# A change to a kernel

A Trainium2 kernel in Tile. Each change is traced through the code before it is run; then its result is given, and at the end why.

## The inputs

From the reference program:

~~~python
kernel_name = 'mk_adaln_d1_jaxref_r4_99c1df'
~~~

The reference program's inputs, by name, type and shape:

~~~text
L0_attn_u: float32 [16, 1024, 256]
L0_attn_log_A: float32 [256]
L0_attn_W_B: float32 [256, 256]
L0_attn_b_B: float32 [256]
L0_attn_W_C: float32 [256, 256]
L0_attn_b_C: float32 [256]
L0_attn_W_D: float32 [256, 256]
L0_attn_b_D: float32 [256]
L0_attn_log_dt: float32 [1]
L0_ffn_W_fc: float32 [1024, 256]
L0_ffn_W_proj: float32 [256, 1024]
L0_c: float32 [16, 256]
L0_wmod: float32 [256, 1536]
~~~

## The kernel

This version passes the check below.

~~~python
from contextlib import ExitStack
import numpy as np
import concourse.bass as bass
import concourse.tile as tile
from concourse import mybir
from concourse._compat import with_exitstack
from concourse.masks import make_identity
F32 = mybir.dt.float32
F32R = mybir.dt.float32r
AF = mybir.ActivationFunctionType
ALU = mybir.AluOpType
PSUM = bass.MemoryType.PSUM
P = 128
D = 256
KD = D // P
FF = 1024
KF = FF // P
NB = 16
T = 1024
TT = 512
SUB = TT // P
TILES = NB * T // TT
EPS = 1e-5
HIDB = 4
OB = 4
BETA, THRESHOLD, STEPS = 0.9, 1.0, 5
def spikes(y):
    one, mem, count = np.float32(THRESHOLD), np.float32(0), 0
    for _ in range(STEPS):
        reset = np.float32(mem - one > 0)
        mem = np.float32(np.float32(np.float32(BETA) * mem) + y) - reset * one
        count += int(mem - one > 0)
    return count
def spike_levels():
    levels = []
    for k in range(1, STEPS + 1):
        lo, hi = 0, int(np.float32(4.0).view(np.int32))
        while hi - lo > 1:
            mid = (lo + hi) // 2
            if spikes(np.int32(mid).view(np.float32)) < k:
                lo = mid
            else:
                hi = mid
        levels.append(float(np.int32(lo).view(np.float32)))
    return levels
class InOrder:
    def __init__(self, tc, engine):
        self.tc, self.engine = tc, engine
    def __getattr__(self, name):
        issue = getattr(self.engine, name)
        def issue_in_order(*args, **kwargs):
            return self.tc.keep_in_program_order(issue(*args, **kwargs))
        return issue_in_order
@with_exitstack
def adaln_kernel(ctx: ExitStack, tc: tile.TileContext, x, xq, w_bT, w_cT, w_dT, w_fcT, w_projT, cols,
                 wmod, out):
    nc = tc.nc
    V, S, PE, G, Q = (InOrder(tc, e) for e in (nc.vector, nc.scalar, nc.tensor, nc.gpsimd, nc.sync))
    levels = spike_levels()
    const = ctx.enter_context(tc.tile_pool(name="const", bufs=1))
    dram = ctx.enter_context(tc.tile_pool(name="dram", bufs=1, space=bass.MemoryType.DRAM))
    io = ctx.enter_context(tc.tile_pool(name="io", bufs=2))
    work = ctx.enter_context(tc.tile_pool(name="work", bufs=2))
    small = ctx.enter_context(tc.tile_pool(name="small", bufs=4))
    ps_f = ctx.enter_context(tc.tile_pool(name="ps_f", bufs=4, space=PSUM))
    ps_y = ctx.enter_context(tc.tile_pool(name="ps_y", bufs=2, space=PSUM))
    ps_p = ctx.enter_context(tc.tile_pool(name="ps_p", bufs=2, space=PSUM))
    def split(hi, lo, src, E=V):
        S.activation(hi, src, AF.Copy)
        E.tensor_tensor(lo, src, hi.bitcast(F32), ALU.subtract)
    xts, xqs = {}, {}
    def load(t):
        if t >= TILES:
            return
        xts[t] = io.tile([P, KD, TT], F32, tag="x", name=f"x_{t}", bufs=2)
        Q.dma_start(out=xts[t], in_=x[t])
    def load_q(t):
        if t >= TILES:
            return
        xqs[t] = io.tile([P, SUB, D], F32, tag="xq", name=f"xq_{t}", bufs=2)
        Q.dma_start(out=xqs[t], in_=xq[t])
    col = const.tile([P, KD * NB + 4 * KD + 1], F32, name="col")
    Q.dma_start(out=col, in_=cols)
    xqs[0] = io.tile([P, SUB, D], F32, tag="xq", name="xq_0", bufs=2)
    for s in (slice(0, 2), slice(2, 4)):
        Q.dma_start(out=xqs[0][:, s], in_=xq[0][:, s])
    cs = col[:, 0:KD * NB].rearrange("p (k b) -> p k b", k=KD)
    la, bb, bc, bd = (col[:, KD * (NB + n):KD * (NB + n + 1)] for n in range(4))
    ldt = col[:, KD * (NB + 4):]
    wm1 = work.tile([P, KD, 3 * D], F32, tag="hid", name="wm1", bufs=HIDB)
    wm2 = work.tile([P, KD, 3 * D], F32, tag="hid", name="wm2", bufs=HIDB)
    wm_v = wmod.rearrange("(k p) n -> p k n", p=P)
    Q.dma_start(out=wm1[:, :, D:2 * D], in_=wm_v[:, :, D:2 * D])
    fb, fcm, fd = (work.tile([P, KD, D], F32, tag="relu", name=n, bufs=3) for n in ("fb", "fc", "fd"))
    Q.dma_start(out=fb, in_=w_bT.rearrange("(k p) n -> p k n", p=P))
    Q.dma_start(out=wm1[:, :, 0:D], in_=wm_v[:, :, 0:D])
    Q.dma_start(out=fd, in_=w_dT.rearrange("(k p) n -> p k n", p=P))
    Q.dma_start(out=wm1[:, :, 2 * D:], in_=wm_v[:, :, 2 * D:3 * D])
    Q.dma_start(out=fcm, in_=w_cT.rearrange("(k p) n -> p k n", p=P))
    load_q(1)
    load(0)
    Q.dma_start(out=wm2, in_=wm_v[:, :, 3 * D:])
    ff = work.tile([P, KD, FF], F32, tag="hid", name="ff", bufs=HIDB)
    Q.dma_start(out=ff, in_=w_fcT.rearrange("(k p) n -> p k n", p=P))
    load_q(2)
    load(1)
    fp = work.tile([P, KF, D], F32, tag="hid", name="fp", bufs=HIDB)
    Q.dma_start(out=fp, in_=w_projT.rearrange("(k p) n -> p k n", p=P))
    load_q(3)
    ident = const.tile([P, P], F32, name="ident")
    make_identity(nc, ident)
    wb = const.tile([P, 2, KD, D], F32R, name="wb")
    wc = const.tile([P, 2, KD, D], F32R, name="wc")
    wd = const.tile([P, 2, KD, D], F32R, name="wd")
    wf = const.tile([P, 2, KD, FF], F32R, name="wf")
    wp = const.tile([P, 2, KF, D], F32R, name="wp")
    bias_b = const.tile([P, KD, NB], F32, name="bias_b")
    bias_f = const.tile([P, KF, NB], F32, name="bias_f")
    s1 = const.tile([P, KD, NB], F32, name="s1")
    s2 = const.tile([P, KD, NB], F32, name="s2")
    sa = const.tile([P, KD, NB], F32, name="sa")
    sb = const.tile([P, KD, NB], F32, name="sb")
    ga = const.tile([P, KD, NB], F32, name="ga")
    gac = const.tile([P, KD, NB], F32, name="gac")
    gb = const.tile([P, KD, NB], F32, name="gb")
    sil = const.tile([P, KD, NB], F32, name="sil")
    edt = const.tile([P, 1], F32, name="edt")
    ea = const.tile([P, KD], F32, name="ea")
    z = const.tile([P, KD], F32, name="z")
    abar = const.tile([P, KD], F32, name="abar")
    def silu_c():
        S.activation(sil, cs, AF.Exp, scale=-1.0)
        S.activation(edt, ldt, AF.Exp)
        S.activation(ea, la, AF.Exp)
        V.tensor_scalar(sil, sil, 1.0, None, ALU.add)
        V.reciprocal(sil, sil)
        V.tensor_tensor(sil, sil, cs, ALU.mult)
    def decay_steps():
        yield V.tensor_scalar(z, ea, edt, -1.0, ALU.mult, ALU.mult)
        yield V.tensor_scalar(z, z, -104.0, 1.0 / 256, ALU.max, ALU.mult)
        factor, r = 1.0, z
        for n in range(9, 1, -1):
            factor *= n
            yield V.scalar_tensor_tensor(abar, r, factor, z, ALU.add, ALU.mult)
            r = abar
        yield V.tensor_scalar(abar, abar, 1.0 / factor, None, ALU.mult)
        for _ in range(8):
            yield V.scalar_tensor_tensor(abar, abar, 2.0, abar, ALU.add, ALU.mult)
        yield V.tensor_scalar(abar, abar, 1.0, None, ALU.add)
    steps = decay_steps()
    def decay(n):
        for _ in range(n):
            next(steps, None)
    def columns(wm, which, name):
        ps = ps_f.tile([P, KD, NB], F32, tag="ps_f", name=f"ps_{name}")
        for m in range(KD):
            at = which * D + m * P
            for k in range(KD):
                PE.matmul(ps[:, m], lhsT=wm[:, k, at:at + P], rhs=sil[:, k], start=k == 0, stop=k == KD - 1)
        return ps
    def clipped(ps, dst, up, factor):
        S.activation(up, ps, AF.Abs)
        V.tensor_scalar(up, up, 0.25, factor, ALU.max, ALU.mult)
        V.tensor_scalar(dst, ps, 0.0, 2.0, ALU.is_ge, ALU.mult)
        V.scalar_tensor_tensor(dst, dst, -1.0, up, ALU.add, ALU.mult)
    PASSES = ((0, 0), (1, 0), (0, 1))
    def products(ps, w, v, first, last, stationary_w, passes=PASSES, shared=False):
        for n, (i, j) in enumerate(passes):
            for k in range(2):
                a, c = w(i, k), v(j, k)
                PE.matmul(ps, lhsT=a if stationary_w else c, rhs=c if stationary_w else a,
                          start=first and n == 0 and k == 0, stop=last and n == len(passes) - 1 and k == 1,
                          skip_group_check=shared)
    norms = {}
    eps = const.tile([P, 1], F32, name="eps")
    V.memset(eps, EPS)
    class Norm:
        pass
    def blocks_of(x):
        return lambda s: x[:, s]
    def moments(key, src, between=lambda: None, blocks=range(SUB)):
        if key not in norms:
            n = norms[key] = Norm()
            n.sts = [small.tile([P, 6], F32, tag=f"st{s}{key[0]}", name=f"st_{key}_{s}", bufs=2)
                     for s in range(SUB)]
        for s in blocks:
            V.bn_stats(norms[key].sts[s], src(s))
            between()
    def aggregate(key):
        n = norms[key]
        n.mv = small.tile([P, SUB, 2], F32, tag="mv", name=f"mv_{key}")
        for s in range(SUB):
            V.bn_aggr(n.mv[:, s], n.sts[s])
    def root_in(key, E):
        n = norms[key]
        n.v = small.tile([P, SUB], F32, tag="v", name=f"v_{key}")
        n.m = small.tile([P, SUB], F32, tag="m", name=f"m_{key}")
        E.tensor_scalar(n.v, n.mv[:, :, 1], EPS, 1.0, ALU.add, ALU.mult)
        E.tensor_scalar(n.m, n.mv[:, :, 0], -1.0, 1.0, ALU.mult, ALU.mult)
    def root(key):
        n = norms[key]
        n.q = small.tile([P, SUB], F32, tag="q", name=f"q_{key}")
        if hasattr(n, "v"):
            S.activation(n.q, n.v, AF.Sqrt)
        else:
            S.activation(n.q, n.mv[:, :, 1], AF.Sqrt, bias=eps)
    def root_inverse(key):
        q = norms[key].q
        V.reciprocal(q, q)
    def newton(key, E, between=lambda: None):
        n = norms[key]
        n.e = small.tile([P, SUB], F32, tag="e", name=f"e_{key}")
        n.r = small.tile([P, SUB], F32, tag="r", name=f"r_{key}")
        E.tensor_tensor(n.e, n.q, n.q, ALU.mult)
        between()
        E.tensor_tensor(n.e, n.e, n.v, ALU.mult)
        between()
        E.tensor_scalar(n.e, n.e, -0.5, 1.5, ALU.mult, ALU.add)
        between()
        E.tensor_tensor(n.r, n.q, n.e, ALU.mult)
        between()
        E.tensor_tensor(n.m, n.m, n.r, ALU.mult)
    def newton_v(key, between=lambda: None):
        n = norms[key]
        n.e, n.r, n.m = (small.tile([P, SUB], F32, tag=tag, name=f"{tag}_{key}") for tag in "erm")
        V.reciprocal(n.q, n.q)
        between()
        V.scalar_tensor_tensor(n.e, n.q, -0.5, n.q, ALU.mult, ALU.mult)
        between()
        V.scalar_tensor_tensor(n.e, n.mv[:, :, 1], EPS, n.e, ALU.add, ALU.mult)
        between()
        V.scalar_tensor_tensor(n.r, n.e, 1.5, n.q, ALU.add, ALU.mult)
        between()
        V.scalar_tensor_tensor(n.m, n.mv[:, :, 0], -1.0, n.r, ALU.mult, ALU.mult)
    def normalise(key, src):
        n = norms.pop(key)
        xn = work.tile([P, SUB, D], F32, tag="xn", name=f"xn_{key}", bufs=3)
        for s in range(SUB):
            dst, at = xn[:, s], src(s)
            if len(at.shape) == 3:
                dst = dst.rearrange("p (m f r) -> p f m r", m=KD, r=32)
                at = at.rearrange("p f (m r) -> p f m r", m=KD)
            S.activation(dst, at, AF.Identity, bias=n.m[:, s:s + 1], scale=n.r[:, s:s + 1])
        xns[key] = xn
    def normalise_by(key, src, engines):
        n = norms.pop(key)
        xn = work.tile([P, SUB, D], F32, tag="xn", name=f"xn_{key}", bufs=3)
        for s, E in enumerate(engines):
            if E is S:
                S.activation(xn[:, s], src(s), AF.Identity, bias=n.m[:, s:s + 1], scale=n.r[:, s:s + 1])
            else:
                E.tensor_scalar(xn[:, s], src(s), n.r[:, s:s + 1], n.m[:, s:s + 1], ALU.mult, ALU.add)
        xns[key] = xn
    def hop(key):
        w = work.tile([P, D // 32, SUB, 32], F32, tag="xn", name=f"w_{key}", bufs=3)
        V.transpose(w.rearrange("p j s u -> p s j u"),
                    xns.pop(key).rearrange("p s (j r) -> p s j r", r=32))
        d = dram.tile([D, TT], F32, tag=f"hop_{key[0]}", name=f"hop_{key}", bufs=2)
        dv = d.rearrange("(j r) (q c) -> q r j c", r=32, q=P // 32)
        for q in range(P // 32):
            Q.dma_start(out=dv[q], in_=w[32 * q:32 * q + 32].rearrange("r j s u -> r j (s u)"))
        v = work.tile([P, KD, TT], F32, tag="turned", name=f"v_{key}", bufs=3)
        Q.dma_start(out=v, in_=d.rearrange("(k p) t -> p k t", p=P))
        vs[key] = v
    def hop_back(t):
        w = work.tile([P, P // 32, SUB, KD, 32], F32, tag="xn", name=f"w_x{t}", bufs=3)
        V.transpose(w.rearrange("p q s m r -> p m (q s) r"),
                    x1s[t].rearrange("p m (j u) -> p m j u", u=32))
        d = dram.tile([P, SUB * D], F32, tag="hop_x", name=f"hop_x{t}", bufs=2)
        dv = d.rearrange("(q u) (f c) -> f u q c", u=32, f=P // 32)
        for f in range(P // 32):
            Q.dma_start(out=dv[f], in_=w[32 * f:32 * f + 32].rearrange("u q s m r -> u q (s m r)"))
        v = work.tile([P, P // 32, SUB, KD * 32], F32, tag="xm", name=f"xm_{t}", bufs=1)
        Q.dma_start(out=v.rearrange("p f s c -> p (f s c)"), in_=d)
        xms[t] = lambda s: v[:, :, s]
    def scale_of(key):
        t = int(key[1:])
        return (s1 if key[0] == "a" else s2)[:, :, t // 2:t // 2 + 1]
    def scaled_hi(key, src):
        hs[key] = work.tile([P, 2, KD, TT], F32R, tag="h", name=f"h_{key}", bufs=3)
        scale = scale_of(key)
        for k in range(KD):
            S.activation(hs[key][:, 0, k], src(k), AF.Identity, scale=scale[:, k])
    def scaled_lo(key, src):
        h, scale = hs[key], scale_of(key)
        for k in range(KD):
            V.scalar_tensor_tensor(h[:, 1, k], src(k), scale[:, k], h[:, 0, k].bitcast(F32),
                                   ALU.mult, ALU.subtract)
    def turned_hi(key):
        scaled_hi(key, lambda k: vs[key][:, k])
    def turned_lo(key):
        scaled_lo(key, lambda k: vs[key][:, k])
        vs.pop(key)
    pts = {}
    def transpose(key, pool=ps_f, tag="ps_f"):
        xn = xns.pop(key)
        for k in range(KD):
            ps = pts[key, k] = pool.tile([P, TT], F32, tag=tag, name=f"pt_{key}_{k}")
            for s in range(SUB):
                dst = ps[:, s * P:(s + 1) * P]
                if key[0] == "a":
                    dst = ps.rearrange("p (q s u) -> p s q u", s=SUB, u=32)[:, s]
                PE.transpose(dst, xn[:, s, k * P:(k + 1) * P], ident)
    def transpose_back(t, pool, tag):
        pm = [pool.tile([P, 2, D], F32, tag=tag, name=f"pm_{t}_{g}") for g in range(2)]
        for m in range(KD):
            for s in range(SUB):
                PE.transpose(pm[s // 2][:, s % 2, m * P:(m + 1) * P], x1s[t][:, m, s * P:(s + 1) * P], ident)
        xms[t] = lambda s: pm[s // 2][:, s % 2]
    ys, vs, xns, hs, xss, xsps, x1s, xms, relus, hids, accs, outs = ({} for _ in range(12))
    pbs = {}
    def state_input(t):
        h = hs[f"a{t}"]
        for m in range(KD):
            ps = pbs[t, m] = ps_f.tile([P, TT], F32, tag="ps_f", name=f"pb_{t}_{m}")
            products(ps, lambda i, k: wb[:, i, k, m * P:(m + 1) * P], lambda j, k: h[:, j, k], True, True, True)
    bus = {}
    def state_bias(t, blocks=range(KD)):
        b = t // 2
        for m in blocks:
            bu = bus[t, m] = work.tile([P, TT], F32, tag="bu", name=f"bu_{t}_{m}")
            S.activation(bu, pbs.pop((t, m)), AF.Identity, bias=bias_b[:, m, b:b + 1])
    def state_scan(t, blocks=range(KD)):
        if t not in xss:
            xss[t] = work.tile([P, KD, TT], F32, tag="xs", name=f"xs_{t}")
        for m in blocks:
            V.tensor_tensor_scan(xss[t][:, m], abar[:, m:m + 1].to_broadcast([P, TT]), bus.pop((t, m)),
                                 xss[t - 1][:, m, TT - 1:TT] if t % 2 else 0.0, ALU.mult, ALU.add)
    def state_hi(t, blocks=slice(0, KD)):
        if t not in xsps:
            xsps[t] = work.tile([P, 2, KD, TT], F32R, tag="xsp", name=f"xsp_{t}", bufs=1)
        S.activation(xsps[t][:, 0, blocks], xss[t][:, blocks], AF.Copy)
    def state_lo(t, blocks=slice(0, KD)):
        V.tensor_tensor(xsps[t][:, 1, blocks], xss[t][:, blocks], xsps[t][:, 0, blocks].bitcast(F32),
                        ALU.subtract)
    def mix_part(t, w, v, first, last):
        for passes in (PASSES[:2], PASSES[2:]):
            for m in range(KD):
                products(ys[t, m], lambda i, k: w[:, i, k, m * P:(m + 1) * P], lambda j, k: v[:, j, k],
                         first and passes[0] == PASSES[0], last and passes[0] != PASSES[0], True, passes, True)
    def mix_h(t):
        for m in range(KD):
            ys[t, m] = ps_y.tile([P, TT], F32, tag="ps_y", name=f"py_{t}_{m}")
        mix_part(t, wd, hs[f"a{t}"], True, False)
    def mix_xs(t):
        mix_part(t, wc, xsps[t], False, True)
    def x1_tile(t):
        x1s[t] = work.tile([P, KD, TT], F32, tag="x1", name=f"x1_{t}", bufs=4)
        return x1s[t]
    def mix_out_late(t):
        b, x1 = t // 2, x1_tile(t)
        for m in range(KD):
            S.activation(x1[:, m], ys.pop((t, m)), AF.Identity, bias=gac[:, m, b:b + 1], scale=ga[:, m, b:b + 1])
        for m in range(KD):
            V.tensor_tensor(x1[:, m], x1[:, m], xts[t][:, m], ALU.add)
    def residual(t, E=G):
        b = t // 2
        for m in range(KD):
            if E is S:
                S.activation(xts[t][:, m], xts[t][:, m], AF.Identity, bias=gac[:, m, b:b + 1])
            else:
                G.tensor_scalar(xts[t][:, m], xts[t][:, m], gac[:, m, b:b + 1], None, ALU.add)
    def mix_out(t):
        b, x1 = t // 2, x1_tile(t)
        for m in range(KD):
            V.scalar_tensor_tensor(x1[:, m], ys.pop((t, m)), ga[:, m, b:b + 1], xts[t][:, m], ALU.mult, ALU.add)
    def expand_begin(t, pair):
        b, h2 = t // 2, hs[f"b{t}"]
        a = relus[t, pair] = work.tile([P, 2, TT], F32, tag="relu", name=f"a_{t}_{pair}", bufs=3)
        ps = [ps_f.tile([P, TT], F32, tag="ps_f", name=f"pf_{t}_{2 * pair + j}") for j in range(2)]
        for j in range(2):
            m = 2 * pair + j
            products(ps[j], lambda i, k: wf[:, i, k, m * P:(m + 1) * P], lambda i, k: h2[:, i, k], True, True, True)
        def rest(part):
            if part == 0:
                for j in range(2):
                    S.activation(a[:, j], ps[j], AF.Relu, bias=bias_f[:, 2 * pair + j, b:b + 1])
            elif part == 1:
                S.activation(a, a, AF.Square)
            else:
                hid = hids[t, pair] = work.tile([P, 2, 2, TT], F32R, tag="hid", name=f"hid_{t}_{pair}", bufs=HIDB)
                S.activation(hid[:, 0], a, AF.Copy)
        return rest
    def expand(t, pair):
        rest = expand_begin(t, pair)
        for part in range(3):
            rest(part)
    def hidden_lo(t, pair, E=V):
        hid, a = hids[t, pair], relus.pop((t, pair))
        for j in (slice(0, 2),) if E is V else (slice(0, 1), slice(1, 2)):
            E.tensor_tensor(hid[:, 1, j], a[:, j], hid[:, 0, j].bitcast(F32), ALU.subtract)
    def contract_part(acc, hid, pair, m, cols, passes=PASSES, first=True):
        at = slice(m * P, (m + 1) * P)
        products(acc, lambda i, k: wp[:, i, 2 * pair + k, at], lambda i, k: hid[:, i, k, cols],
                 first and pair == 0 and passes[0] == PASSES[0], pair == KF // 2 - 1 and passes[-1] == PASSES[-1], True,
                 passes, True)
    def contract(t, pair):
        for passes in (PASSES[:2], PASSES[2:]):
            for m in range(KD):
                if (t, m) not in accs:
                    accs[t, m] = ps_p.tile([P, TT], F32, tag="ps_p", name=f"pp_{t}_{m}")
                contract_part(accs[t, m], hids[t, pair], pair, m, slice(None), passes)
    def spike(t, ps, at, between=lambda: None):
        o = outs[t, at] = work.tile(list(ps.shape), F32, tag="o", name=f"o_{t}", bufs=OB)
        V.tensor_scalar(o, ps, levels[0], None, ALU.is_gt)
        for n, level in enumerate(levels[1:]):
            V.scalar_tensor_tensor(o, ps, level, o, ALU.is_gt, ALU.add)
            if n == 0:
                between()
    def gated(t, at):
        b, m, o = t // 2, at[0], outs[t, at]
        S.activation(o, o, AF.Copy, scale=gb[:, m, b:b + 1])
    def output(t, at, E=G):
        b, (m, c) = t // 2, at
        o = outs.pop((t, at))
        cols = slice(c, c + o.shape[-1])
        if E is G:
            G.tensor_tensor(o, o, x1s[t][:, m, cols], ALU.add)
        else:
            V.scalar_tensor_tensor(o, o, gb[:, m, b:b + 1], x1s[t][:, m, cols], ALU.mult, ALU.add)
        Q.dma_start(out=out[t, :, m, cols], in_=o)
    def last_tile(t):
        b, h2 = t // 2, hs[f"b{t}"]
        half = TT // 2
        hid = {}
        def expand_half(g, pair):
            if pair not in hid:
                hid[pair] = work.tile([P, 2, 2, TT], F32R, tag="hid", name=f"hid_{t}_{pair}", bufs=HIDB)
            a = work.tile([P, 2, half], F32, tag="relu", name=f"a_{t}_{pair}_{g}", bufs=3)
            at = slice(g * half, (g + 1) * half)
            for j in range(2):
                m = 2 * pair + j
                ps = ps_f.tile([P, half], F32, tag="ps_f", name=f"pf_{t}_{m}_{g}")
                products(ps, lambda i, k: wf[:, i, k, m * P:(m + 1) * P], lambda i, k: h2[:, i, k, at],
                         True, True, True)
                S.activation(a[:, j], ps, AF.Relu, bias=bias_f[:, m, b:b + 1])
            S.activation(a, a, AF.Square)
            split(hid[pair][:, 0, :, at], hid[pair][:, 1, :, at], a)
        expand_half(0, 0)
        expand_half(0, 1)
        contract(t - 1, 3)
        for m in range(KD):
            output(t - 2, (m, 0))
        for m in range(KD):
            spike(t - 1, accs.pop((t - 1, m)), (m, 0))
            expand_half(0, 2 + m)
        acc = ps_p.tile([P, KD, half], F32, tag="ps_p", name=f"pp_{t}_0")
        for g in range(2):
            expand_half(1, g)
            gated(t - 1, (g, 0))
            output(t - 1, (g, 0))
            for pair in (2 * g, 2 * g + 1):
                for m in range(KD):
                    contract_part(acc[:, m], hid[pair], pair, m, slice(0, half), first=m == 0)
        spike(t, acc, (slice(0, KD), 0))
        for pair in (2, 3):
            expand_half(1, pair)
        o = outs[t, (slice(0, KD), 0)]
        for m in range(KD):
            S.activation(o[:, m], o[:, m], AF.Copy, scale=gb[:, m, b:b + 1])
        output(t, (slice(0, KD), 0))
        late = {}
        for m in range(KD):
            late[m] = ps_y.tile([P, half], F32, tag="ps_y", name=f"pp_{t}_{m}_1")
        for m, pairs in ((0, (0, 1, 2)), (1, (0,)), (0, (3,)), (1, (1, 2, 3))):
            for pair in pairs:
                contract_part(late[m], hid[pair], pair, m, slice(half, TT))
            if 3 in pairs:
                spike(t, late[m], (m, half))
                if m == 0:
                    gated(t, (m, half))
                output(t, (m, half), G if m == 0 else V)
    def halves(w, wt, n, at):
        S.activation(w[:, 0, n, at], wt[:, n, at], AF.Copy)
    def halves_lo(w, wt, n, at, E):
        E.tensor_tensor(w[:, 1, n, at], wt[:, n, at], w[:, 0, n, at].bitcast(F32), ALU.subtract)
    def fc(pair):
        return slice(None), slice(2 * pair * P, (2 * pair + 2) * P)
    def proj(pair):
        return slice(2 * pair, 2 * pair + 2), slice(None)
    zero = work.tile([P, TT], F32, tag="turned", name="zero", bufs=3)
    V.memset(zero, 0.0)
    ps_zero = ps_y.tile([P, TT], F32, tag="ps_y", name="ps_zero")
    def run_idle(n):
        for _ in range(n):
            PE.matmul(ps_zero, lhsT=zero[:, 0:P].bitcast(F32R), rhs=zero.bitcast(F32R), start=True, stop=True)
    run_idle(12)
    silu_c()
    S.activation(sa[:, 0, 0:1], edt, AF.Sqrt)
    ps_ca = columns(wm1, 1, "ca")
    run_idle(3)
    ps_sa = columns(wm1, 0, "sa")
    run_idle(3)
    decay(3)
    moments("a0", blocks_of(xqs[0]), between=lambda: decay(1))
    aggregate("a0")
    root("a0")
    S.activation(wb[:, 0], fb, AF.Identity, scale=edt)
    newton_v("a0", lambda: decay(1))
    normalise_by("a0", blocks_of(xqs[0]), (V, S, V, S))
    S.activation(sa, ps_sa, AF.Copy)
    V.tensor_scalar(s1, ps_ca, 1.0, None, ALU.add)
    V.scalar_tensor_tensor(wb[:, 1], fb, edt, wb[:, 0].bitcast(F32), ALU.mult, ALU.subtract)
    transpose("a0")
    decay(5)
    ps_bb = ps_p.tile([P, KD, NB], F32, tag="ps_p", name="ps_bb")
    for m in range(KD):
        for k in range(KD):
            PE.matmul(ps_bb[:, m], lhsT=fb[:, k, m * P:(m + 1) * P], rhs=sa[:, k],
                      start=k == 0, stop=k == KD - 1)
    scaled_hi("a0", lambda k: pts["a0", k])
    scaled_lo("a0", lambda k: pts["a0", k])
    S.activation(wd[:, 0], fd, AF.Copy)
    for m in range(KD):
        V.tensor_scalar(bias_b[:, m], ps_bb[:, m], bb[:, m:m + 1], edt, ALU.add, ALU.mult)
    decay(8)
    V.tensor_tensor(wd[:, 1], fd, wd[:, 0].bitcast(F32), ALU.subtract)
    S.activation(wc[:, 0], fcm, AF.Copy)
    state_input(0)
    state_bias(0)
    state_scan(0, (0,))
    moments("a1", blocks_of(xqs[1]), blocks=(0, 1))
    mix_h(0)
    ps_ga = columns(wm1, 2, "ga")
    ps_bd = ps_p.tile([P, KD, NB], F32, tag="ps_p", name="ps_bd")
    for m in range(KD):
        for k in range(KD):
            PE.matmul(ps_bd[:, m], lhsT=fd[:, k, m * P:(m + 1) * P], rhs=sa[:, k],
                      start=k == 0, stop=k == KD - 1)
    def shift_gate():
        S.activation(gac, ps_ga, AF.Abs)
        yield V.tensor_scalar(ga, ps_ga, 0.0, 2.0, ALU.is_ge, ALU.mult)
        yield V.tensor_scalar(gac, gac, 0.25, None, ALU.max)
        yield V.scalar_tensor_tensor(ga, ga, -1.0, gac, ALU.add, ALU.mult)
        for m in range(KD):
            yield V.tensor_scalar(gac[:, m], ps_bd[:, m], bc[:, m:m + 1], bd[:, m:m + 1], ALU.add, ALU.add)
        yield V.tensor_tensor(gac, gac, ga, ALU.mult)
    state_hi(0, slice(0, 1))
    state_scan(0, (1,))
    moments("a1", blocks_of(xqs[1]), blocks=(2, 3))
    aggregate("a1")
    root("a1")
    state_hi(0, slice(1, 2))
    V.tensor_tensor(wc[:, 1], fcm, wc[:, 0].bitcast(F32), ALU.subtract)
    state_lo(0, slice(0, 1))
    gates = shift_gate()
    newton_v("a1", lambda: next(gates, None))
    state_lo(0, slice(1, 2))
    for _ in gates:
        pass
    normalise_by("a1", blocks_of(xqs[1]), (S, S, V, S))
    mix_xs(0)
    transpose("a1")
    ps_cb = columns(wm2, 1, "cb")
    ps_sb = columns(wm2, 0, "sb")
    mix_out_late(0)
    V.tensor_scalar(s2, ps_cb, 1.0, None, ALU.add)
    scaled_hi("a1", lambda k: pts["a1", k])
    S.activation(sb, ps_sb, AF.Copy)
    transpose_back(0, ps_p, "ps_p")
    scaled_lo("a1", lambda k: pts["a1", k])
    moments("b0", xms[0])
    aggregate("b0")
    state_input(1)
    state_bias(1, (0,))
    root("b0")
    halves(wf, ff, *fc(0))
    state_bias(1, (1,))
    newton_v("b0")
    normalise_by("b0", xms[0], (V, S, V, S))
    halves_lo(wf, ff, *fc(0), V)
    mix_h(1)
    ps_bf = [ps_p.tile([P, n, NB], F32, tag="ps_p", name=f"ps_bf{n}") for n in (2, KF - 2)]
    def shift_f(ps, m0):
        for m in range(ps.shape[1]):
            for k in range(KD):
                PE.matmul(ps[:, m], lhsT=ff[:, k, (m0 + m) * P:(m0 + m + 1) * P], rhs=sb[:, k],
                          start=k == 0, stop=k == KD - 1)
    def shift_taken(ps, m0):
        V.tensor_copy(bias_f[:, m0:m0 + ps.shape[1]], ps)
    transpose("b0")
    shift_f(ps_bf[0], 0)
    scaled_hi("b0", lambda k: pts["b0", k])
    scaled_lo("b0", lambda k: pts["b0", k])
    shift_taken(ps_bf[0], 0)
    halves(wf, ff, *fc(1))
    halves_lo(wf, ff, *fc(1), G)
    load(2)
    def first_period():
        r0 = expand_begin(0, 0)
        moments("a2", blocks_of(xqs[2]))
        aggregate("a2")
        r0(0)
        root("a2")
        halves(wf, ff, *fc(2))
        state_scan(1)
        newton_v("a2")
        shift_f(ps_bf[1], 2)
        shift_taken(ps_bf[1], 2)
        r0(1)
        halves_lo(wf, ff, *fc(2), V)
        clipped(columns(wm2, 2, "gb"), gb, sil, 1.0 / STEPS)
        residual(2, S)
        r1 = expand_begin(0, 1)
        normalise_by("a2", blocks_of(xqs[2]), (S, V, S, V))
        load_q(4)
        hop("a2")
        r1(0)
        state_hi(1)
        state_lo(1)
        r0(2)
        hidden_lo(0, 0)
        halves(wp, fp, *proj(0))
        halves_lo(wp, fp, *proj(0), V)
        r1(1)
        r2 = expand_begin(0, 2)
        r1(2)
        hidden_lo(0, 1)
        halves(wp, fp, *proj(1))
        halves_lo(wp, fp, *proj(1), V)
        mix_xs(1)
        mix_out_late(1)
        r2(0)
        moments("a3", blocks_of(xqs[3]))
        aggregate("a3")
        root("a3")
        contract(0, 0)
        newton_v("a3")
        turned_hi("a2")
        turned_lo("a2")
        r2(1)
        transpose_back(1, ps_f, "ps_f")
        moments("b1", xms[1])
        aggregate("b1")
        normalise("a3", blocks_of(xqs[3]))
        load_q(5)
        hop("a3")
        root("b1")
        halves(wf, ff, *fc(3))
        newton_v("b1")
        halves_lo(wf, ff, *fc(3), V)
        contract(0, 1)
        r2(2)
        state_input(2)
        state_bias(2)
        state_scan(2)
        normalise("b1", xms[1])
        halves(wp, fp, *proj(2))
        halves_lo(wp, fp, *proj(2), V)
        hidden_lo(0, 2)
        mix_h(2)
        state_hi(2)
        state_lo(2)
        halves(wp, fp, *proj(3))
        halves_lo(wp, fp, *proj(3), V)
        r3 = expand_begin(0, 3)
        r3(0)
        moments("a4", blocks_of(xqs[4]))
        aggregate("a4")
        r3(1)
        r3(2)
        turned_hi("a3")
        turned_lo("a3")
        root("a4")
        newton_v("a4")
        hidden_lo(0, 3)
        normalise("a4", blocks_of(xqs[4]))
        hop("a4")
        contract(0, 2)
        transpose("b1")
        mix_xs(2)
        mix_out(2)
        hop_back(2)
        load(3)
        state_input(3)
        state_bias(3)
        scaled_hi("b1", lambda k: pts["b1", k])
        scaled_lo("b1", lambda k: pts["b1", k])
        state_scan(3)
        state_hi(3)
        state_lo(3)
        contract(0, 3)
        mix_h(3)
    def second_period():
        spike(0, accs.pop((0, 0)), (0, 0))
        spike(0, accs.pop((0, 1)), (1, 0))
        load(4)
        load_q(6)
        residual(3)
        expand(1, 0)
        expand(1, 1)
        hidden_lo(1, 0, G)
        moments("b2", xms[2])
        aggregate("b2")
        turned_hi("a4")
        root("b2")
        newton_v("b2")
        normalise("b2", xms[2])
        hidden_lo(1, 1)
        turned_lo("a4")
        hop("b2")
        mix_xs(3)
        mix_out(3)
        moments("a5", blocks_of(xqs[5]))
        expand(1, 2)
        hidden_lo(1, 2)
        hop_back(3)
        aggregate("a5")
        expand(1, 3)
        contract(1, 0)
        root("a5")
        newton_v("a5")
        contract(1, 1)
        hidden_lo(1, 3)
        state_input(4)
        state_bias(4)
        state_scan(4)
        turned_hi("b2")
        turned_lo("b2")
        normalise("a5", blocks_of(xqs[5]))
        hop("a5")
        contract(1, 2)
        state_hi(4)
        state_lo(4)
        mix_h(4)
        for m in range(KD):
            gated(0, (m, 0))
        contract(1, 3)
    def period(t):
        one, two, three, four = (t + n < TILES for n in range(1, 5))
        b1, a3, a4 = f"b{t + 1}", f"a{t + 3}", f"a{t + 4}"
        load(t + 3)
        load_q(t + 5)
        spike(t - 1, accs.pop((t - 1, 0)), (0, 0))
        if one:
            moments(b1, xms[t + 1])
            aggregate(b1)
        if t > 1:
            for m in range(KD):
                output(t - 2, (m, 0))
        if two:
            residual(t + 2)
        expand(t, 0)
        root(b1)
        if three:
            spike(t - 1, accs.pop((t - 1, 1)), (1, 0), lambda: newton_v(b1))
            expand(t, 1)
            normalise(b1, xms[t + 1])
            hidden_lo(t, 0)
            hidden_lo(t, 1)
            hop(b1)
        else:
            newton_v(b1)
            spike(t - 1, accs.pop((t - 1, 1)), (1, 0))
            normalise(b1, xms[t + 1])
            expand(t, 1)
            hop(b1)
            hidden_lo(t, 0)
            hidden_lo(t, 1)
        if four:
            moments(a4, blocks_of(xqs[t + 4]))
        if two:
            mix_xs(t + 2)
            mix_out(t + 2)
        if three:
            turned_hi(a3)
        expand(t, 2)
        if four:
            aggregate(a4)
            root_in(a4, G)
        if three:
            turned_lo(a3)
        if two:
            hop_back(t + 2)
        contract(t, 0)
        if four:
            root(a4)
            root_inverse(a4)
            newton(a4, G)
        hidden_lo(t, 2)
        contract(t, 1)
        if three:
            expand(t, 3)
        else:
            turned_hi(b1)
            turned_lo(b1)
            expand(t, 3)
        hidden_lo(t, 3)
        if three:
            state_input(t + 3)
            state_bias(t + 3)
            state_scan(t + 3)
        if three:
            turned_hi(b1)
            turned_lo(b1)
        if four:
            normalise(a4, blocks_of(xqs[t + 4]))
            hop(a4)
        contract(t, 2)
        if three:
            state_hi(t + 3)
            state_lo(t + 3)
            mix_h(t + 3)
        for m in range(KD):
            gated(t - 1, (m, 0))
        if three:
            contract(t, 3)
    def period_before_last(t):
        b1 = f"b{t + 1}"
        rest = expand_begin(t, 0)
        rest(0)
        moments(b1, xms[t + 1])
        aggregate(b1)
        root(b1)
        newton_v(b1)
        contract(t - 1, 3)
        rest(1)
        normalise(b1, xms[t + 1])
        rest(2)
        spike(t - 1, accs.pop((t - 1, 0)), (0, 0))
        hop(b1)
        for m in range(KD):
            output(t - 2, (m, 0))
        expand(t, 1)
        spike(t - 1, accs.pop((t - 1, 1)), (1, 0))
        hidden_lo(t, 0)
        expand(t, 2)
        hidden_lo(t, 1)
        rest = expand_begin(t, 3)
        rest(0)
        hidden_lo(t, 2)
        rest(1)
        contract(t, 0)
        rest(2)
        contract(t, 1)
        turned_hi(b1)
        turned_lo(b1)
        for m in range(KD):
            gated(t - 1, (m, 0))
        hidden_lo(t, 3)
        contract(t, 2)
    first_period()
    second_period()
    for t in range(2, TILES - 2):
        period(t)
    period_before_last(TILES - 2)
    last_tile(TILES - 1)
_INS = ["x", "xq", "w_bT", "w_cT", "w_dT", "w_fcT", "w_projT", "cols", "wmod"]
def kernel(L0_attn_u, L0_attn_log_A, L0_attn_W_B, L0_attn_b_B, L0_attn_W_C, L0_attn_b_C, L0_attn_W_D,
           L0_attn_b_D, L0_attn_log_dt, L0_ffn_W_fc, L0_ffn_W_proj, L0_c, L0_wmod):
    import concourse.bacc as bacc
    from concourse.bass_utils import run_bass_kernel_spmd
    def rows(v):
        v = np.asarray(v)
        return v.reshape(KD, P, -1).transpose(1, 0, 2).reshape(P, -1)
    laid = {
        "x": np.asarray(L0_attn_u).reshape(TILES, TT, KD, P).transpose(0, 3, 2, 1),
        "xq": np.asarray(L0_attn_u).reshape(TILES, P // 32, SUB, 32, D).transpose(0, 1, 3, 2, 4).reshape(TILES, P, SUB, D),
        "w_bT": np.asarray(L0_attn_W_B).T, "w_cT": np.asarray(L0_attn_W_C).T,
        "w_dT": np.asarray(L0_attn_W_D).T,
        "w_fcT": np.asarray(L0_ffn_W_fc).T, "w_projT": np.asarray(L0_ffn_W_proj).T,
        "cols": np.concatenate([rows(np.asarray(L0_c).T), rows(L0_attn_log_A), rows(L0_attn_b_B),
                                rows(L0_attn_b_C), rows(L0_attn_b_D),
                                np.broadcast_to(np.asarray(L0_attn_log_dt), (P, 1))], axis=1),
        "wmod": L0_wmod,
    }
    nc = bacc.Bacc("TRN2", target_bir_lowering=False, num_devices=1)
    arrays, args = {}, []
    for name in _INS:
        a = np.ascontiguousarray(laid[name])
        arrays[f"in_{name}"] = a
        args.append(nc.dram_tensor(f"in_{name}", a.shape, mybir.dt.from_np(a.dtype), kind="ExternalInput").ap())
    out = nc.dram_tensor("out_0", (TILES, P, KD, TT), F32, kind="ExternalOutput").ap()
    with tile.TileContext(nc) as tc:
        adaln_kernel(tc, *args, out)
    r = run_bass_kernel_spmd(nc, [arrays], core_ids=[0])
    laid_out = np.asarray(r.results[0]["out_0"]).reshape(TILES, P, KD, TT)
    return laid_out.transpose(0, 3, 2, 1).reshape(NB, T, D)
~~~

## The check

Each version is built for the chip and then run in the instruction-level simulator with its race detector on. The run must end, and the outputs must be finite and agree with the reference within bounds. A version can fail by a data race, a semaphore race, a deadlock, NaN or inf, wrong values, a read of memory that it has not written, or a refusal by the build. The simulator fills memory that was never written with NaN and refuses most reads of bytes that still belong to an earlier tile. Tile gives a tile its slot at its first write; tiles of one tag take their slots in the order in which the code first writes them, while other ready work may be reordered; a deadlock over slots is found when the kernel is built.

## Change 1, to the kernel above

~~~diff
--- before.py
+++ after.py
@@ -124,7 +124,8 @@
     gac = const.tile([P, KD, NB], F32, name="gac")
     gb = const.tile([P, KD, NB], F32, name="gb")
     sil = const.tile([P, KD, NB], F32, name="sil")
-    edt = const.tile([P, 1], F32, name="edt")
+    edt_eps = const.tile([P, 2], F32, name="edt")
+    edt, eps = edt_eps[:, 0:1], edt_eps[:, 1:2]
     ea = const.tile([P, KD], F32, name="ea")
     z = const.tile([P, KD], F32, name="z")
     abar = const.tile([P, KD], F32, name="abar")
@@ -172,7 +173,6 @@
                           start=first and n == 0 and k == 0, stop=last and n == len(passes) - 1 and k == 1,
                           skip_group_check=shared)
     norms = {}
-    eps = const.tile([P, 1], F32, name="eps")
     V.memset(eps, EPS)
     class Norm:
         pass
@@ -570,19 +570,19 @@
     normalise_by("b0", xms[0], (V, S, V, S))
     halves_lo(wf, ff, *fc(0), V)
     mix_h(1)
-    ps_bf = [ps_p.tile([P, n, NB], F32, tag="ps_p", name=f"ps_bf{n}") for n in (2, KF - 2)]
-    def shift_f(ps, m0):
-        for m in range(ps.shape[1]):
+    def shift_f(pair):
+        ps = ps_p.tile([P, 2, NB], F32, tag="ps_p", name=f"ps_bf{pair}")
+        for j in range(2):
+            m = 2 * pair + j
             for k in range(KD):
-                PE.matmul(ps[:, m], lhsT=ff[:, k, (m0 + m) * P:(m0 + m + 1) * P], rhs=sb[:, k],
+                PE.matmul(ps[:, j], lhsT=ff[:, k, m * P:(m + 1) * P], rhs=sb[:, k],
                           start=k == 0, stop=k == KD - 1)
-    def shift_taken(ps, m0):
-        V.tensor_copy(bias_f[:, m0:m0 + ps.shape[1]], ps)
+        return lambda: V.tensor_copy(bias_f[:, 2 * pair:2 * pair + 2], ps)
     transpose("b0")
-    shift_f(ps_bf[0], 0)
+    shift_taken = shift_f(0)
     scaled_hi("b0", lambda k: pts["b0", k])
     scaled_lo("b0", lambda k: pts["b0", k])
-    shift_taken(ps_bf[0], 0)
+    shift_taken()
     halves(wf, ff, *fc(1))
     halves_lo(wf, ff, *fc(1), G)
     load(2)
@@ -595,13 +595,12 @@
         halves(wf, ff, *fc(2))
         state_scan(1)
         newton_v("a2")
-        shift_f(ps_bf[1], 2)
-        shift_taken(ps_bf[1], 2)
+        shift_f(1)()
         r0(1)
         halves_lo(wf, ff, *fc(2), V)
-        clipped(columns(wm2, 2, "gb"), gb, sil, 1.0 / STEPS)
         residual(2, S)
         r1 = expand_begin(0, 1)
+        clipped(columns(wm2, 2, "gb"), gb, sil, 1.0 / STEPS)
         normalise_by("a2", blocks_of(xqs[2]), (S, V, S, V))
         load_q(4)
         hop("a2")
@@ -613,6 +612,7 @@
         halves(wp, fp, *proj(0))
         halves_lo(wp, fp, *proj(0), V)
         r1(1)
+        shift_f(2)()
         r2 = expand_begin(0, 2)
         r1(2)
         hidden_lo(0, 1)
@@ -626,6 +626,7 @@
         root("a3")
         contract(0, 0)
         newton_v("a3")
+        shift_f(3)()
         turned_hi("a2")
         turned_lo("a2")
         r2(1)
~~~

### Trace

1. The diff, hunk by hunk.
 - `edt` and `eps` become columns 0 and 1 of one `[P, 2]` const tile, `edt_eps`.
 - The separate `eps` tile goes; `V.memset(eps, EPS)` stays.
 - `ps_bf` (tiles of 2 and 6 blocks, tag `ps_p`) goes. `shift_f(pair)` now makes a `[P, 2, NB]` tile in `ps_p`, runs four matmuls and returns a copy into `bias_f[:, 2*pair:2*pair+2]`.
 - In `first_period`, `shift_f(1)()` replaces the six-block pair, and `clipped(columns(wm2, 2, "gb"), ...)` moves behind `r1 = expand_begin(0, 1)`.
 - `shift_f(2)()` is added before `r2 = expand_begin(0, 2)`.
 - `shift_f(3)()` is added after `contract(0, 0)` and `newton_v("a3")`.

2. Is any byte of `edt_eps` read before it is written? `V.memset(eps, EPS)` writes column 1. `S.activation(edt, ldt, AF.Exp)` in `silu_c()` writes column 0. `silu_c()` is called after the memset and before `decay(3)`, which reads `edt`; `root("a0")`, the first reader of `eps`, comes later still. Each view is `[P, 1]` fp32 at a 4-byte multiple, legal as a scalar or bias operand. No reader takes both columns, so this closes.

3. Does each `bias_f` block exist before its reader? `r0(0)` reads blocks 0 and 1, written by the first `shift_taken()`. `r1(0)` reads 2 and 3, written by `shift_f(1)()`. `r2(0)` reads 4 and 5, written by `shift_f(2)()`. `r3(0)` reads 6 and 7, written by `shift_f(3)()`. The range 0..7 is covered once, in source order.

4. Are the matmul groups inside one bank sound? For pair 2, j=0 runs k=0 with start and k=1 with stop, into `ps[:, 0]`; then j=1 does the same into `ps[:, 1]`. The second start clears bits but not data, as the Trainium skill's PSUM page states, and group 0 is already finished. The VectorE copy from PSUM into fp32 SBUF is legal. Nothing is lost.

5. Is `ff` still live when `shift_f(3)` reads it? Tag `hid` has 4 slots: `wm1`, `wm2`, `ff`, `fp`. `hid_0_0` at `r0(2)` replaces `wm1`, and `hid_0_1` at `r1(2)` replaces `wm2`. The moved `columns(wm2, 2, "gb")` precedes `r1(2)`. `shift_f(3)` and `halves_lo(wf, ff, *fc(3), V)` both come before `hid_0_2` at `r2(2)`. The weights remain available.

6. Does moving `ps_gb` upset `ps_f` with 4 slots? First writes now run pf_0_0, pf_0_1, pf_0_2, pf_0_3, ps_gb. The fifth needs one freed tile; pf_0_0 is freed by `r0(0)`, already issued before it and dependent on nothing later. pf_0_4 then takes pf_0_1's slot. `sil` is overwritten in `clipped` only after the matmuls of `columns` have read it, a dependence that is tracked. This closes too.

7. Next the tag `ps_p`, `bufs=2`. Is it possible to enlarge it silently? The pools hold 4 + 2 + 2 = 8 banks, all of PSUM, so exactly two `ps_p` tiles can be live. First writes in order:
 - `ps_bb`, `ps_bd`, each read by a VectorE operation soon after.
 - `pm_0_0`, `pm_0_1` from `transpose_back(0, ps_p, "ps_p")`, last read by `normalise_by("b0", ...)`.
 - `ps_bf0`, freed by `shift_taken()`.
 - `ps_bf1`, freed by its copy at once.
 - `ps_bf2`, freed by its copy, before `contract(0, 0)`.
 - `pp_0_0`, `pp_0_1`, first written in `contract(0, 0)`.
 - `ps_bf3`, first written in `shift_f(3)()`.
 Up to `ps_bf2` every predecessor is released by earlier code.

8. Who frees a slot for `ps_bf3`? `contract(0, 0)` runs `accs[t, m] = ps_p.tile(...)` for m=0 and m=1, so both slots are taken. These accumulators are reused by `contract(0, 1)`, `contract(0, 2)` and `contract(0, 3)`. Their last readers are `spike(0, accs.pop((0, 0)), (0, 0))` and `spike(0, accs.pop((0, 1)), (1, 0))`, at the head of `second_period`. `ps_bf3` thus needs the release of `pp_0_0` or `pp_0_1`, which waits for a spike.

9. Could the spikes finish before `shift_f(3)` runs? The spike of either accumulator needs the matmuls of `contract(0, 3)`. PE is wrapped in `InOrder`, whose calls go through `keep_in_program_order`, and those matmuls come after `shift_f(3)` on PE. So PE stands at the first matmul into `ps_bf3`, waiting for a slot that only later PE work can free.

10. Would reordering break the cycle? Even apart from queue order, `contract(0, 3)` reads `hids[0, 3]`, made from the `r3(0)` activation with `bias=bias_f[:, 6:8]` blocks. Those blocks come from the copy out of `ps_bf3`. The chain is `ps_bf3` slot → spike → `contract(0, 3)` → `r3(0)` → `bias_f` 6 and 7 → `ps_bf3`. It is a closed data cycle, independent of the schedule. The old code first wrote the six-block tile before `contract(0, 0)` and had no such chain.

11. Remaining placement: `shift_f(2)` sits before the accumulators and is copied out before `r2(0)`, so it adds no cycle. Later periods are unaltered.

12. Weighing: the shared `edt_eps`, the `bias_f` coverage, `ff` lifetime and the `ps_f` order all close. The one fault is the third simultaneous `ps_p` tile at `shift_f(3)()`, certain on every schedule and met when slots are assigned. The forecast is a slot deadlock found at the build.

Verdict before the run: it deadlocks (chance of passing: 2 in 100).

### Result

The version deadlocked.

~~~text
DeadlockException: Deadlock detected!
Tile ps_bf3_663 (needed by I-664, InstMatmult from kernel.py::52) is waiting for a slot of tag 'ps_p' of pool 'ps_p' (bufs=2); all of that tag's slots are held by pp_0_0_641, pp_0_1_646.
If the tiles on a line above must be live at the same time, raise bufs= for their tag or give some of them another tag.
  line 875, in kernel: with tile.TileContext(nc) as tc:
~~~

## Trying a fix

Steps 8 to 10 already found it: `ps_bf3_663`, needed by I-664, waits while `pp_0_0_641` and `pp_0_1_646` hold both `ps_p` slots (bufs=2). The added `shift_f(3)()` must precede `contract(0, 0)`; PSUM has no spare bank for a third slot.

~~~diff
--- before.py
+++ after.py
@@ -625,7 +625,7 @@
         aggregate("a3")
         root("a3")
+        shift_f(3)()
         contract(0, 0)
         newton_v("a3")
-        shift_f(3)()
         turned_hi("a2")
         turned_lo("a2")
~~~

`ps_bf3` now follows `ps_bf2` and needs only `ps_bf1`'s slot, freed by an earlier copy. The two accumulators then take the slots of `ps_bf2` and `ps_bf3`, each released by a VectorE copy that precedes `contract(0, 0)`. `ff` and `sb` are still live, and blocks 6 and 7 are ready before `r3(0)`. The pools stay at eight banks. A second fault behind the first, perhaps around the moved `ps_gb`, is the remaining small risk. Chance of passing: 93 in 100.

The patched version passed the check.

The pass confirms that the moved `shift_f(3)()` lets the build assign every `ps_p` slot; the patched version was not run on a chip. It cures the fault, giving up only the later place of this call. The try's "must precede `contract(0, 0)`" is too strong: by the code, in the late place a `ps_f` tile would also do, as `r2(0)` has read `pf_0_4` and `pf_0_5`; that variant was not run.

## Why change 1 failed

The deciding rule is that a tile takes its slot at its first write, in code order within a tag. It comes from the stated check; the count of two comes from the code. Before the change, the six-block tile was written and copied out before `contract(0, 0)`, so no bias block waited for a slot that an accumulator held.

On a chip. The build stops while the instructions are being ordered, so no program exists and nothing reaches a chip.

The trace in hindsight. The forecast was right. Step 8 decided it by listing both `ps_p` slots as held by the accumulators until the spikes; steps 9 and 10 closed the ring through PE order and through `bias_f`. The patched version keeps the shared `edt_eps`, the moved `columns(wm2, 2, "gb")` and `shift_f(2)()`, so its pass agrees with steps 2, 6 and 11. The data ring of step 10, taken without PE order, was not run separately.

To carry over. When a tile's first write is moved later under a shared tag, list the tiles holding that tag's slots at that write. The move deadlocks if all slots are held and every holder's release depends on the moved tile's result or on work that must stay behind it; one holder that can be released without them is enough.
